# A change to a kernel

A Trainium2 kernel in raw Bass. Each change is traced through the code before it is run; then its result is given, and at the end why.

## The inputs

From the reference program:

~~~python
kernel_name = 'mk_decoder_postln_d1_seqx_r4_8337d4'
~~~

The reference program's inputs, by name, type and shape:

~~~text
x: float32 [16, 256, 256]
ctx_1024: float32 [16, 256, 256]
L0_attn_Wk: float32 [256, 256]
L0_attn_Wq: float32 [256, 256]
L0_attn_Wv: float32 [256, 256]
L0_attn_Wo: float32 [256, 256]
L0_attn_bo: float32 [256]
L0_attn_kln_g: float32 [16]
L0_attn_kln_b: float32 [16]
L0_attn_qln_g: float32 [16]
L0_attn_qln_b: float32 [16]
L0_xattn_Wq: float32 [256, 256]
L0_xattn_bq: float32 [256]
L0_xattn_Wk: float32 [256, 256]
L0_xattn_bk: float32 [256]
L0_xattn_Wv: float32 [256, 256]
L0_xattn_bv: float32 [256]
L0_xattn_Wo: float32 [256, 256]
L0_xattn_bo: float32 [256]
L0_ffn_router_w: float32 [8, 256]
L0_ffn_w1: float32 [8, 512, 256]
L0_ffn_b1: float32 [8, 512]
L0_ffn_w2: float32 [8, 256, 512]
L0_ffn_b2: float32 [8, 256]
~~~

## The kernel

This version passes the check below. Parts that the changes do not touch are left out, as marked.

~~~python
from contextlib import ExitStack
from itertools import count as counting
import numpy as np
import concourse.bass as bass
from concourse import mybir
F32 = mybir.dt.float32
BF16 = mybir.dt.bfloat16
I32 = mybir.dt.int32
ALU = mybir.AluOpType
ACT = mybir.ActivationFunctionType
AX = mybir.AxisListType
P = 128
B, T, E, H = 16, 256, 256, 16
D = E // H
NT = T // P
KC = E // P
N = B * T
NE, F, TOPK = 8, 512, 2
FC = F // P
EPS = 1e-5
GRP = 4
NG = H // GRP
PADDED = 32
MASKED = -1e30
LOWEST = -3e38
MAGIC = 0x5F3759DF - 2 ** 31
REGION = N + P
PADS = NE * REGION
ROW = 272
COL_CW, COL_ID = E, E + NE
TILES = (TOPK * N + NE * (P - 1)) // P + 1
TILES += TILES % 2
LNB = 4
BLOCKS = 2 * B
QK_AT, V_AT, SQUARE_AT, VAR_AT, CHAIN_AT, SCALE_AT = 0, 2, 2, 3, 4, 5
TURN_Q01, TURN_K01, TURN_Q23, TURN_K23 = 6, 7, 7, 9
SCORE_AT, MAXT_AT, EXP_AT, WEIGH_AT = 8, 12, 13, 14
OUT_AT, PROJECT_AT, LN_AT = 18, 19, 21
ROUTE_AT = 25
QUARTERS = 4 * (BLOCKS - 1) + ROUTE_AT + 5
BATCHES = {B + 3: 4, B + 7: 4, B + 11: 4, B + 13: 2, B + 14: 1, B + 15: 1}
ROUTED = 8
def block_at(q, at):
    n, rest = divmod(q - at, 4)
    return n if rest == 0 and 0 <= n < BLOCKS else None
def group_at(q, at):
    u = q - at
    return divmod(u, NG) if 0 <= u < NG * BLOCKS else None
def crossed(n):
    return n >= B
def ring_places():
    jobs = []
    def place(name, n, only=True):
        if n is not None and only:
            jobs.append((name, n))
    for q in range(QUARTERS):
        r = q % 4
        if r == 0:
            place("maxT", block_at(q, MAXT_AT))
            n = block_at(q, QK_AT)
            place("x1T", n, n is not None and crossed(n))
        elif r == 1:
            n = block_at(q, ROUTE_AT)
            place("x2T", n, n is not None and crossed(n))
            place("k23", block_at(q, TURN_K23))
        elif r == 2:
            place("o0", block_at(q, OUT_AT))
        else:
            place("onT", block_at(q, PROJECT_AT))
        place("pv", group_at(q, WEIGH_AT))
        if r == 0:
            place("qk0", block_at(q, QK_AT))
        elif r == 1:
            place("qk1", block_at(q, QK_AT + 1))
            n = block_at(q, ROUTE_AT)
            place("logits", n, n is not None and crossed(n))
        elif r == 2:
# ... lines 78 to 84 left out
            n = block_at(q, ROUTE_AT + 2)
            place("rank", n, n in BATCHES)
    return {job: i for i, job in enumerate(jobs)}
RING = ring_places()
class Signal:
    def __init__(self, sem, n, first=0):
        self.sem, self.n, self.first = sem, n, first
    def after(self, b, k=None):
        return (b - self.first) * self.n + (self.n if k is None else k)
    def begun(self, b, k=None):
        v = self.after(b, k)
        return not isinstance(v, int) or v > 0
    def counter(self, b):
        k = [0]
        def count():
            k[0] += 1
            return self.after(b, k[0])
        return count
class Paired:
    def __init__(self, sems, n):
        self.sems, self.n = sems, n
    def after(self, b, p):
        return (b - p) * (self.n // 2) + self.n
def rsqrt_steps(dve, sem, count, v, hv, y, t0, t1):
    dve.tensor_scalar(t0.bitcast(I32), v.bitcast(I32), 1, None, ALU.logical_shift_right).then_inc(sem, 1)
    dve.wait_ge(sem, count())
    dve.tensor_scalar(y.bitcast(I32), t0.bitcast(I32), -1.0, float(MAGIC), ALU.mult, ALU.add).then_inc(sem, 1)
    dve.wait_ge(sem, count())
    for _ in range(3):
        dve.tensor_tensor(t0, y, y, ALU.mult).then_inc(sem, 1)
        dve.wait_ge(sem, count())
        dve.tensor_tensor(t1, t0, hv, ALU.mult).then_inc(sem, 1)
        dve.wait_ge(sem, count())
        dve.scalar_tensor_tensor(out=y, in0=t1, scalar=1.5, in1=y, op0=ALU.subtract, op1=ALU.mult
                                 ).then_inc(sem, 1)
        dve.wait_ge(sem, count())
def decoder_block(nc, x, xT, ctxT, wqk_self, wv_self, wo_self, wq_x, wk_x, wv_x, wo_x, bo_self, bo_x,
                  gains, shifts, bq_x, bk_x, bv_x, rope, router, w1, b1, w2, b2, consts, tables, out):
    acc_dram = nc.dram_tensor("acc_dram", (N + P, E), F32, kind="Internal").ap()
    xs_dram = nc.dram_tensor("xs_dram", (PADS + P, ROW), F32, kind="Internal").ap()
    with ExitStack() as ctx:
        def sb(name, shape, dt=F32):
            return ctx.enter_context(nc.sbuf_tensor(name, shape, dt))
        def sem(name):
            return ctx.enter_context(nc.semaphore(name))
        def signal(name, n, first=0):
            return Signal(sem(name), n, first)
        def paired(name, n):
            return Paired([sem(f"{name}_{p}") for p in range(2)], n)
        def apart(eng):
            eng.sem_inc(passed, 1)
        ident = sb("ident", [P, P])
        identb = sb("identb", [P, P], BF16)
        maskb = sb("maskb", [P, P], BF16)
        trib = sb("trib", [P, P], BF16)
        onesb = sb("onesb", [P, P], BF16)
        small = sb("small", [P, 256])
        w_qk = sb("w_qk", [P, KC, 2 * E])
        w_v = sb("w_v", [P, KC, E])
        w_o = sb("w_o", [P, KC, E])
        wx_q = sb("wx_q", [P, KC, E])
        wx_k = sb("wx_k", [P, KC, E])
        wx_v = sb("wx_v", [P, KC, E])
        wx_o = sb("wx_o", [P, KC, E])
        bo = sb("bo", [P, 2, E])
        gv = sb("gv", [P, 4])
        cs = sb("cs", [P, 2, NT, 2, D])
        rb = sb("rb", [P, NT, 2 * E])
        rw = sb("rw", [P, KC, NE])
        w2s = sb("w2s", [P, FC, NE, E])
        rows_all = sb("rows_all", [P, N // P, ROW])
        big = sb("big", [P, KC * NE * F])
        qkT = big[:, 0:6144].rearrange("p (b q g t) -> p b q g t", b=3, q=2, g=NG)
        pad = big[:, 6144:8192].rearrange("p (t q h d) -> p t q h d", t=NT, q=2, h=H)
        w1s = big[:].rearrange("p (c e f) -> p c e f", c=KC, e=NE)
        pT = sb("pT", [P, 2, GRP, NT * T])
        vaug = sb("vaug", [P, 4, NT, H, PADDED])
        oT = sb("oT", [P, 2, NG, T])
        qkn = sb("qkn", [P, 2, NT, 2 * E])
        sq = sb("sq", [P, NT, 2 * E])
        xin = sb("xin", [P, 2, KC, T])
        xb = sb("xb", [P, 2, NT, E])
        x1T = sb("x1T", [P, KC, T])
        x2T = sb("x2T", [P, KC, T])
        on = sb("on", [P, NT, E])
        onT = sb("onT", [P, KC, T])
        y = sb("y", [P, NT, E])
        part = sb("part", [P, 2, 3, GRP, NG])
        nmaxT = sb("nmaxT", [H, T])
        rec = sb("rec", [P, NT, H])
        bst = sb("bst", [P, LNB, 6])
        vv = sb("vv", [P, 4 + 64])
        chain = sb("chain", [P, 4, 4 + 64])
        shift = sb("shift", [P, NT])
        lg = sb("lg", [P, ROUTED, NE])
        lg2 = sb("lg2", [P, ROUTED, NE])
        top = sb("top", [P, 2, ROUTED])
        first = sb("first", [P, 2, ROUTED])
        rev = sb("rev", [P, NE])
        oh = sb("oh", [P, ROUTED, TOPK, NE])
        sel = sb("sel", [P, ROUTED, TOPK, NE])
        ohb = sb("ohb", [P, ROUTED + 1, NE], BF16)
        rank = sb("rank", [P, ROUTED, NE])
        carry = sb("carry", [P, NE])
        posf = sb("posf", [P, ROUTED * TOPK])
        posi = sb("posi", [P, 2, ROUTED * TOPK], I32)
        prob = sb("prob", [P, ROUTED, TOPK])
        odds = sb("odds", [P, 3, ROUTED])
        zrow = sb("zrow", [P, ROW])
        cnt = sb("cnt", [P, 8, NE])
        cnti = sb("cnti", [P, 2, NE], I32)
        tbl = sb("tbl", [P, 2, TILES])
        tbli = sb("tbli", [P, 2, TILES], I32)
        rowid = sb("rowid", [P, 2, 1], I32)
        meta = sb("meta", [P, 2, NE + 1])
        mv = sb("mv", [P, LNB, 2])
        ls = sb("ls", [P, 5, LNB])
        b1s = vaug[:].rearrange("p a t h d -> p (a t h d)").rearrange("p (e f) -> p e f", e=NE)
        pflat = pT[:].rearrange("p u h t -> p (u h t)")
        b2s = pflat[:, 0:NE * E].rearrange("p (e f) -> p e f", e=NE)
        lnx = pflat[:, NE * E:2 * NE * E].rearrange("p (a n e) -> p a n e", a=2, n=LNB)
        oflat = oT[:].rearrange("p u g t -> p (u g t)")
        rows = oflat[:, 0:2 * ROW].rearrange("p (a e) -> p a e", a=2)
        xsT = oflat[:, 544:544 + 2 * E].rearrange("p (a e) -> p a e", a=2)
        ye = oflat[:, 1056:1056 + 2 * E].rearrange("p (a e) -> p a e", a=2)
        hpre = qkn[:, 0]
        hact = qkn[:, 1]
        hT = sq[:]
        cst = pflat[:, 0:3 * P].rearrange("p (a t) -> p a t", a=3)
        bqk = pflat[:, 512:512 + 2 * E].rearrange("p (q e) -> p q e", q=2)
        bv = pflat[:, 1024:1024 + E]
        bvT = pflat[:, 1280:1280 + E].rearrange("p (c t) -> p c t", c=KC)
        gb = pflat[:, 1536:1536 + 2 * NT * 2 * D].rearrange("p (a t q d) -> p a t q d", a=2, t=NT, q=2)
        gp = pflat[:, 1792:1792 + 4 * P].rearrange("p (j i d) -> p j i d", j=4, i=GRP)
        turned_bias = pflat[:, 2304:2304 + 2 * E].rearrange("p (q e) -> p q e", q=2)
        wm = pflat[:, 2816:2816 + 64]
        PS = ctx.enter_context(nc.psum_tensor("PS", [P, 4096], F32))
        def bank(k):
            return PS[:, k * 512:(k + 1) * 512]
        S_BANK, ST_BANK = (2, 3, 0, 1), (2, 3, 4, 5)
        S_HALF, ST_HALF = (PS[:, 1024:2048], PS[:, 0:1024]), (PS[:, 1024:2048], PS[:, 2048:3072])
        passed = sem("passed")
        early_in, late_in = sem("early_in"), sem("late_in")
        ident_ready, centered = sem("ident_ready"), sem("centered")
        init_link, pool_ready = sem("init_link"), sem("pool_ready")
        gp_ready, gp_pe, gv_ready = sem("gp_ready"), sem("gp_pe"), sem("gv_ready")
        bvT_pe, bvT_ready = sem("bvT_pe"), sem("bvT_ready")
        vbias_pe, bo_ready, bias_link = sem("vbias_pe"), sem("bo_ready"), sem("bias_link")
        xin_in, xb_in = paired("xin_in", 16), paired("xb_in", 16)
        ring_filled = [sem("ring_filled_0"), sem("ring_filled_1")]
        ring_drained = [sem("ring_drained_0"), sem("ring_drained_1")]
        squared, head_var = sem("squared"), sem("head_var")
        chain_link, scaled = sem("chain_link"), sem("scaled")
        rope_link, summed, roped = sem("rope_link"), sem("summed"), sem("roped")
        scores_pe, max_a, max_b = sem("scores_pe"), sem("max_a"), sem("max_b")
        combined, max_in = sem("combined"), sem("max_in")
        scoresT_pe, exp_a, exp_b = sem("scoresT_pe"), sem("exp_a"), sem("exp_b")
        masked = sem("masked")
        rec_ready = sem("rec_ready")
        xb_ready, y_link = sem("xb_ready"), sem("y_link")
        shift_ready, row_ready = sem("shift_ready"), sem("row_ready")
        x2_out = sem("x2_out")
        router_link, gap_ready, odds_ready = sem("router_link"), sem("gap_ready"), sem("odds_ready")
        hot_ready, cw_ready, rank_ready = sem("hot_ready"), sem("cw_ready"), sem("rank_ready")
        place_ready = sem("place_ready")
        scattered = [sem("scattered_0"), sem("scattered_1")]
        moe_in, biases_in = sem("moe_in"), sem("biases_in")
        table_link = signal("table_link", 20)
        table_ready = sem("table_ready")
        pads_out = sem("pads_out")
        pads_scattered = sem("pads_scattered")
        rows_in = paired("rows_in", 16)
        meta_ready = signal("meta_ready", 1)
        xsT_pe, xsT_ready = signal("xsT_pe", 1), signal("xsT_ready", 1)
        h_pe, hpre_ready, hact_ready = signal("h_pe", 1), signal("hpre_ready", 1), signal("hact_ready", 1)
        hT_pe, hT_ready = signal("hT_pe", 1), signal("hT_ready", 1)
        y_pe, ye_link = signal("y_pe", 1), signal("ye_link", 3)
        added = signal("added", 16)
        ln_in, ln_out = paired("ln_in", 16), signal("ln_out", 16)
        ln_link, ln_ready = signal("ln_link", 2 * LNB + 2 + 11), signal("ln_ready", LNB)
        N_EARLY, N_LATE, N_POOL = 2, 16, 6
        iota8 = small[:, 0:8]
        iota8_region = small[:, 8:16]
        pcol = small[:, 16:17]
        idcol = small[:, 17:18]
        jrow = small[:, 32:32 + TILES]
        tri8 = small[:, 128:192].rearrange("p (e f) -> p e f", e=NE)
        assert 32 + TILES <= 128
        def bc(ap, n):
            return ap.unsqueeze(len(ap.shape)).to_broadcast(list(ap.shape) + [n])
        def ring_slot(job):
            return bank(6 + RING[job] % 2)
        def filled_by(job):
            return ring_filled[RING[job] % 2]
        def drained_by(job):
            return ring_drained[RING[job] % 2]
        def await_room(pe, job):
            if RING[job] >= 2:
                pe.wait_ge(drained_by(job), RING[job] // 2)
        def await_filled(eng, job):
            eng.wait_ge(filled_by(job), RING[job] // 2 + 1)
        def await_drained(eng, job):
            eng.wait_ge(drained_by(job), RING[job] // 2 + 1)
        def tile_rows(n, t):
            return rows_all[:, (n % B) * NT + t, 0:E]
        def batch_tiles(last):
            k = BATCHES[last]
            return NT * k, (last - k + 1 - B) * NT
        def batch_of(n):
            return min(last for last in BATCHES if last >= n)
        def batch_index(last):
            return sorted(BATCHES).index(last)
        def scattered_by(j):
            return 16 * TOPK * NT * sum(BATCHES[last] for last in sorted(BATCHES)[j % 2:j + 1:2])
        def over_tiles(step, loop):
            step(0, None, 0)
            step(1, 0, 1)
            step(2, 1, 0)
            with loop(1, TILES // 2 - 1) as i:
                step(2 * i + 1, 2 * i, 1)
                step(2 * i + 2, 2 * i + 1, 0)
            step(TILES - 1, TILES - 2, 1)
            step(None, TILES - 1, 0)
        def over_ln(step, loop):
            step(0, 0)
            step(1, 1)
            with loop(1, N // P // LNB // 2) as i:
                step(2 * i, 0)
                step(2 * i + 1, 1)
        def expert_of(eng, j):
            return eng.value_load(tbli[0:1, 0, bass.ds(j, 1)], min_val=0, max_val=NE - 1)
        block = ctx.enter_context(nc.Block())
        @block.sync
        def _(sp):
            def load_xin(n):
                if n is None:
                    return
                if n >= 2:
                    await_filled(sp, ("v", n - 2))
                src = (ctxT if crossed(n) else xT).rearrange("(c p) n -> p c n", p=P)
                s = n % B
                sp.dma_start(xin[:, n % 2], src[:, :, s * T:(s + 1) * T]).then_inc(xin_in.sems[n % 2], 16)
            def load_xb(n):
                if n is None or crossed(n):
                    return
                if n >= 2:
                    await_drained(sp, ("wo", n - 2))
                src = x.rearrange("(n p) e -> p n e", p=P)
                sp.dma_start(xb[:, n % 2], src[:, n * NT:(n + 1) * NT, :]).then_inc(xb_in.sems[n % 2], 16)
            def lay_max(n):
                if n is None:
                    return
                await_drained(sp, ("maxT", n))
                for i in range(GRP):
                    sp.dma_start(qkT[PADDED * i + D:PADDED * i + D + 1, n % 3, 0],
                                 nmaxT[GRP * i:GRP * i + GRP, :]).then_inc(max_in, 16)
            def store_x2(n):
                if n is None or not crossed(n):
                    return
                sp.wait_ge(row_ready, n + 1)
                dst = acc_dram[0:N, :].rearrange("(n p) e -> p n e", p=P)
                s = n - B
                sp.dma_start(dst[:, s * NT:(s + 1) * NT, :], rows_all[:, s * NT:(s + 1) * NT, 0:E]
                             ).then_inc(x2_out, 16)
            sp.dma_start(cst, consts).then_inc(early_in, 16)
            sp.dma_start(w_qk[:], wqk_self).then_inc(early_in, 16)
            load_xin(0)
# ... lines 352 to 376 left out
            def tile(f, b, fp):
                if f is None:
                    return
                apart(sp)
                start = sp.value_load(tbli[0:1, 1, bass.ds(f, 1)], min_val=0, max_val=PADS)
                if meta_ready.begun(f - 2):
                    sp.wait_ge(meta_ready.sem, meta_ready.after(f - 2))
                apart(sp)
                if xsT_pe.begun(f - 2):
                    sp.wait_ge(xsT_pe.sem, xsT_pe.after(f - 2))
                apart(sp)
                sp.dma_start(rows[:, fp, :], xs_dram[bass.ds(start, P), :]).then_inc(rows_in.sems[fp], 16)
            over_tiles(tile, sp.Fori)
            sp.wait_ge(added.sem, added.after(TILES - 1))
            acc = acc_dram[0:N, :].rearrange("(g n p) e -> g p n e", p=P, n=LNB)
            res = out.rearrange("(g n p) e -> g p n e", p=P, n=LNB)
            n_groups = N // P // LNB
            def load_ln(g, p):
                sp.dma_start(lnx[:, p], acc[bass.ds(g, 1)].rearrange("o p n e -> (o p) n e")
                             ).then_inc(ln_in.sems[p], 16)
            def store_ln(g, p):
                sp.wait_ge(ln_ready.sem, ln_ready.after(g))
                apart(sp)
                sp.dma_start(res[bass.ds(g, 1)].rearrange("o p n e -> (o p) n e"), lnx[:, p]
                             ).then_inc(ln_out.sem, 16)
            load_ln(0, 0)
            load_ln(1, 1)
            with sp.Fori(0, n_groups // 2 - 1) as i:
                for p in range(2):
                    store_ln(2 * i + p, p)
                    sp.wait_ge(ln_out.sem, ln_out.after(2 * i + p))
                    apart(sp)
                    load_ln(2 * i + 2 + p, p)
            for p in range(2):
                store_ln(n_groups - 2 + p, p)
            sp.wait_ge(ln_out.sem, ln_out.after(n_groups - 1))
        @block.tensor
        def _(pe):
            def score(u):
                if u is None:
                    return
                n, g = u
                k = NG * n + g
                if g == 0:
                    await_drained(pe, ("q01", n))
                    await_drained(pe, ("k01", n))
                elif g == 2:
                    await_drained(pe, ("q23", n))
                    await_drained(pe, ("k23", n))
                if k >= 1:
                    pe.wait_ge(max_b, k)
                    pe.wait_ge(max_a, k)
                before = k + SCORE_AT - EXP_AT - 1
                if before >= 0:
                    pe.wait_ge(exp_a, before + 1)
                a = qkT[:, n % 3]
                cross = crossed(n)
                if not cross:
                    for i in range(GRP):
                        diagonal = bank(S_BANK[i])[:, 0:2 * T].rearrange("p (t k) -> p t k", t=2)[:, :, 0:P]
                        pe.matmul(diagonal, identb[:], maskb[:].unsqueeze(1).to_broadcast([P, NT, P]),
                                  start=True, stop=False, skip_group_check=True)
                for t in range(NT):
                    for i in range(GRP):
                        r0 = PADDED * i
                        q = a[r0:r0 + D, 0, g, t * P:(t + 1) * P]
                        if cross:
                            o = bank(S_BANK[i])[:, t * T:(t + 1) * T]
                            ins = pe.matmul(o, q, a[r0:r0 + D, 1, g, :], start=True, stop=True)
                        elif t == 0:
                            o = bank(S_BANK[i])[:, 0:P]
                            ins = pe.matmul(o, q, a[r0:r0 + D, 1, g, 0:P], start=False, stop=True,
                                            skip_group_check=True)
                        else:
                            o = bank(S_BANK[i])[:, P:P + T]
                            ins = pe.matmul(o, q, a[r0:r0 + D, 1, g, :], start=False, stop=True,
                                            skip_group_check=True)
                ins.then_inc(scores_pe, 1)
            def score_T(u, q):
                if u is None:
                    return
                n, g = u
                k = NG * n + g
                if g == 0:
                    pe.wait_ge(max_in, 64 * (n + 1))
                other = group_at(q, SCORE_AT)
                if other is not None:
                    pe.wait_ge(max_a, NG * other[0] + other[1] + 1)
                if k >= 1:
                    pe.wait_ge(exp_a, k)
                    pe.wait_ge(exp_b, k)
                a = qkT[:, n % 3]
                for kt in range(NT):
                    for i in range(GRP):
                        r0, r1 = PADDED * i, PADDED * i + D + 1
                        keys = a[r0:r1, 1, g, kt * P:(kt + 1) * P]
                        q0 = 0 if crossed(n) else kt * P
                        o = bank(ST_BANK[i])[:, kt * T:kt * T + T - q0]
                        ins = pe.matmul(o, keys, a[r0:r1, 0, g, q0:T], start=True, stop=True)
                ins.then_inc(scoresT_pe, 1)
            def weigh(u):
                if u is None:
                    return
                n, g = u
                k = NG * n + g
                job = ("pv", u)
                if g == 0:
                    await_drained(pe, ("v", n))
                if crossed(n):
                    pe.wait_ge(exp_a, k + 1)
                    pe.wait_ge(exp_b, k + 1)
                else:
                    pe.wait_ge(masked, 2 * (k + 1))
                await_room(pe, job)
                o = ring_slot(job)
                for kt in range(NT):
                    for i in range(GRP):
                        q0 = 0 if crossed(n) else kt * P
                        ins = pe.matmul(o[PADDED * i:PADDED * (i + 1), q0:T], vaug[:, n % 4, kt, GRP * g + i, :],
                                        pT[:, k % 2, i, kt * T:kt * T + T - q0],
                                        start=(kt == 0), stop=(kt == NT - 1), skip_group_check=True)
                ins.then_inc(filled_by(job), 1)
            def turn_max(n):
# ... lines 500 to 507 left out
                for t in range(NT):
                    ins = pe.transpose(ring_slot(job)[0:H, t * P:(t + 1) * P],
                                       part[:, n % 2, t].rearrange("p i g -> p (i g)"), ident[:])
                ins.then_inc(filled_by(job), 1)
            def turn_rows(job, n, s):
                pe.wait_ge(row_ready, s + 1)
                await_room(pe, job)
                for t in range(NT):
                    for c in range(KC):
                        o = (c * NT + t) * P
                        ins = pe.transpose(ring_slot(job)[:, o:o + P], tile_rows(n, t)[:, c * P:(c + 1) * P],
                                           ident[:])
                ins.then_inc(filled_by(job), 1)
            def turn_x1(n):
                if n is not None and crossed(n):
                    turn_rows(("x1T", n), n, n - B)
            def turn_x2(n):
                if n is not None and crossed(n):
                    turn_rows(("x2T", n), n, n)
# ... lines 527 to 563 left out
            def turn_qk(name, n, qk, half):
# ... lines 565 to 572 left out
                for j in range(2):
                    for t in range(NT):
                        g = 2 * half + j
                        src = pad[:, t, qk, GRP * g:GRP * (g + 1), :].rearrange("p h d -> p (h d)")
                        ins = pe.transpose(ring_slot(job)[:, j * T + t * P:j * T + (t + 1) * P], src, ident[:])
                ins.then_inc(filled_by(job), 1)
            def turn_o(n, t):
                if n is None:
                    return
                job = (("o0", "o1")[t], n)
                await_drained(pe, ("pv", (n, NG - 1)))
                await_room(pe, job)
                for g in range(NG):
                    ins = pe.transpose(ring_slot(job)[:, g * P:(g + 1) * P], oT[:, n % 2, g, t * P:(t + 1) * P],
                                       ident[:])
                ins.then_inc(filled_by(job), 1)
            def turn_on(n):
                if n is None:
                    return
                job = ("onT", n)
                await_drained(pe, ("o0", n))
                await_drained(pe, ("o1", n))
                await_room(pe, job)
                for t in range(NT):
                    for c in range(KC):
                        o = (c * NT + t) * P
                        ins = pe.transpose(ring_slot(job)[:, o:o + P], on[:, t, c * P:(c + 1) * P], ident[:])
                ins.then_inc(filled_by(job), 1)
            def project_o(n):
                if n is None:
                    return
                job = ("wo", n)
                await_drained(pe, ("onT", n))
                await_room(pe, job)
                w = wx_o if crossed(n) else w_o
                for t in range(NT):
                    for c in range(KC):
                        ins = pe.matmul(ring_slot(job)[:, t * E:(t + 1) * E], onT[:, c, t * P:(t + 1) * P],
                                        w[:, c, :], start=(c == 0), stop=(c == KC - 1))
                ins.then_inc(filled_by(job), 1)
            def rate(n):
                if n is None or not crossed(n):
                    return
                job = ("logits", n)
                await_drained(pe, ("x2T", n))
                await_room(pe, job)
                for t in range(NT):
                    for c in range(KC):
                        ins = pe.matmul(ring_slot(job)[:, t * NE:(t + 1) * NE], x2T[:, c, t * P:(t + 1) * P],
                                        rw[:, c, :], start=(c == 0), stop=(c == KC - 1))
                ins.then_inc(filled_by(job), 1)
            def count_tokens(n):
                if n not in BATCHES:
                    return
                job = ("rank", n)
                nt, _ = batch_tiles(n)
                pe.wait_ge(hot_ready, batch_index(n) + 1)
                await_room(pe, job)
                o = ring_slot(job)
                hot = ohb[:].rearrange("p j e -> p (j e)")
                pe.matmul(o[:, 0:(nt + 1) * NE], trib[:], hot[:, 0:(nt + 1) * NE], start=True, stop=False,
                          skip_group_check=True)
                for d in range(1, nt + 1):
                    ins = pe.matmul(o[:, d * NE:(nt + 1) * NE], onesb[:], hot[:, 0:(nt + 1 - d) * NE],
                                    start=False, stop=(d == nt), skip_group_check=True)
                ins.then_inc(filled_by(job), 1)
            def prepare_gains():
                pe.wait_ge(gp_ready, 1)
                for j in range(4):
                    ins = pe.transpose(bank(0)[:, j * P:(j + 1) * P], gp[:, j].rearrange("p i d -> p (i d)"),
                                       ident[:])
                ins.then_inc(gp_pe, 1)
            def prepare_bias():
                for c in range(KC):
                    ins = pe.transpose(bank(1)[:, c * P:(c + 1) * P], bv[:, c * P:(c + 1) * P], ident[:])
                ins.then_inc(bvT_pe, 1)
                pe.wait_ge(bvT_ready, 1)
                for c in range(KC):
                    ins = pe.matmul(bank(4)[:, 0:E], bvT[:, c, :], wx_o[:, c, :], start=(c == 0),
                                    stop=(c == KC - 1))
                ins.then_inc(vbias_pe, 1)
            pe.wait_ge(ident_ready, 1)
            for q in range(QUARTERS):
                r = q % 4
                score(group_at(q, SCORE_AT))
                if r == 0:
                    turn_max(block_at(q, MAXT_AT))
                    turn_x1(block_at(q, QK_AT))
                elif r == 1:
                    turn_x2(block_at(q, ROUTE_AT))
                    turn_qk("k23", block_at(q, TURN_K23), 1, 1)
                elif r == 2:
                    turn_o(block_at(q, OUT_AT), 0)
                else:
                    turn_on(block_at(q, PROJECT_AT))
                weigh(group_at(q, WEIGH_AT))
                score_T(group_at(q, EXP_AT), q)
                if r == 0:
                    project_qk(block_at(q, QK_AT), 0)
                elif r == 1:
                    project_qk(block_at(q, QK_AT + 1), 1)
                    rate(block_at(q, ROUTE_AT))
                elif r == 2:
                    project_v(block_at(q, V_AT))
                    turn_o(block_at(q, OUT_AT), 1)
                    turn_qk("q01", block_at(q, TURN_Q01), 0, 0)
                else:
                    turn_qk("k01", block_at(q, TURN_K01), 1, 0)
                    project_o(block_at(q, PROJECT_AT))
                    turn_qk("q23", block_at(q, TURN_Q23), 0, 1)
                    count_tokens(block_at(q, ROUTE_AT + 2))
                if q == 2:
                    prepare_gains()
                    prepare_bias()
            pe.wait_ge(table_ready, 2)
            pe.wait_ge(moe_in, 32)
            def moe_bank(n, p):
                return PS[:, (2 * n + p) * 512:(2 * n + p + 1) * 512]
            def tile(f, b, fp):
                bp = 1 - fp
                if f is not None:
                    pe.wait_ge(rows_in.sems[fp], rows_in.after(f, fp))
                    if xsT_ready.begun(f - 2):
                        pe.wait_ge(xsT_ready.sem, xsT_ready.after(f - 2))
                    for c in range(KC):
                        ins = pe.transpose(moe_bank(0, fp)[:, c * P:(c + 1) * P], rows[:, fp, c * P:(c + 1) * P],
                                           ident[:])
                    ins.then_inc(xsT_pe.sem, 1)
                if b is not None:
                    pe.wait_ge(hact_ready.sem, hact_ready.after(b))
                    if hT_ready.begun(b - 2):
                        pe.wait_ge(hT_ready.sem, hT_ready.after(b - 2))
                    for c in range(FC):
                        ins = pe.transpose(moe_bank(2, bp)[:, c * P:(c + 1) * P], hact[:, bp, c * P:(c + 1) * P],
                                           ident[:])
                    ins.then_inc(hT_pe.sem, 1)
                if f is not None:
# ... lines 710 to 731 left out
            def drain_maxT(n):
                if n is None:
                    return
                job = ("maxT", n)
                await_filled(act, job)
                if n >= 1:
                    act.wait_ge(max_in, 64 * n)
                act.activation(nmaxT[:], ring_slot(job)[0:H, 0:T], ACT.Copy).then_inc(drained_by(job), 1)
            def drain_x1T(n):
                if n is None or not crossed(n):
                    return
                job = ("x1T", n)
                await_filled(act, job)
                if n > B:
                    await_filled(act, ("qk1", n - 1))
                act.activation(x1T[:].rearrange("p c t -> p (c t)"), ring_slot(job), ACT.Copy
                               ).then_inc(drained_by(job), 1)
            def drain_x2T(n):
                if n is None or not crossed(n):
                    return
                job = ("x2T", n)
                await_filled(act, job)
                if n > B:
                    await_filled(act, ("logits", n - 1))
                act.activation(x2T[:].rearrange("p c t -> p (c t)"), ring_slot(job), ACT.Copy
                               ).then_inc(drained_by(job), 1)
            def drain_onT(n):
                if n is None:
                    return
                job = ("onT", n)
                await_filled(act, job)
                if n >= 1:
                    await_filled(act, ("wo", n - 1))
                act.activation(onT[:].rearrange("p c t -> p (c t)"), ring_slot(job), ACT.Copy
                               ).then_inc(drained_by(job), 1)
# ... lines 767 to 782 left out
            def drain_pv(u):
                if u is None:
                    return
                n, g = u
                job = ("pv", u)
                await_filled(act, job)
                if g == 0 and n >= 2:
                    await_filled(act, ("o1", n - 2))
                act.activation(oT[:, n % 2, g, :], ring_slot(job)[:, 0:T], ACT.Copy
                               ).then_inc(drained_by(job), 1)
            def drain_qk(n, t):
                if n is None or crossed(n):
                    return
                job = (("qk0", "qk1")[t], n)
                await_filled(act, job)
                if t == 0 and n >= 2:
                    act.wait_ge(scaled, n - 1)
                act.activation(qkn[:, n % 2, t, :], ring_slot(job), ACT.Copy).then_inc(drained_by(job), 1)
# ... lines 801 to 827 left out
            def square(n):
                if n is None or crossed(n):
                    return
                await_drained(act, ("qk0", n))
                await_drained(act, ("qk1", n))
                if n >= 1:
                    act.wait_ge(head_var, n)
                act.activation(sq[:].rearrange("p t e -> p (t e)"), qkn[:, n % 2].rearrange("p t e -> p (t e)"),
                               ACT.Square, scale=float(D) ** -0.5).then_inc(squared, 1)
            def normalise(n):
                if n is None:
                    return
                act.wait_ge(shift_ready, n + 1)
                for t in range(NT):
                    ins = act.activation(tile_rows(n, t), y[:, t, :], ACT.Identity, bias=shift[:, t:t + 1],
                                         scale=chain[:, 2, 2 + t:3 + t])
                ins.then_inc(row_ready, 1)
            def exp_gap(n):
                if n not in BATCHES:
                    return
                nt, _ = batch_tiles(n)
                act.wait_ge(gap_ready, batch_index(n) + 1)
                act.activation(odds[:, 1, 0:nt], odds[:, 0, 0:nt], ACT.Exp).then_inc(odds_ready, 1)
            for q in range(QUARTERS):
                r = q % 4
                if r == 0:
                    drain_maxT(block_at(q, MAXT_AT))
                    drain_x1T(block_at(q, QK_AT))
                elif r == 1:
                    drain_x2T(block_at(q, ROUTE_AT))
                    drain_turned("k23", block_at(q, TURN_K23), 1, 1)
                elif r == 3:
                    drain_onT(block_at(q, PROJECT_AT))
                drain_pv(group_at(q, WEIGH_AT))
                weights(group_at(q, EXP_AT), 0)
                weights(group_at(q, EXP_AT), 1)
                if r == 0:
                    drain_qk(block_at(q, QK_AT), 0)
                elif r == 1:
                    drain_qk(block_at(q, QK_AT + 1), 1)
                    normalise(block_at(q, LN_AT))
                elif r == 2:
                    drain_v(block_at(q, V_AT))
                    drain_turned("q01", block_at(q, TURN_Q01), 0, 0)
                    square(block_at(q, SQUARE_AT))
                else:
                    drain_turned("k01", block_at(q, TURN_K01), 1, 0)
                    drain_turned("q23", block_at(q, TURN_Q23), 0, 1)
                    exp_gap(block_at(q, ROUTE_AT + 2))
            act.wait_ge(table_ready, 2)
            def tile(f, b, fp):
                if f is None:
                    return
                act.wait_ge(xsT_pe.sem, xsT_pe.after(f))
                if h_pe.begun(f - 2):
                    act.wait_ge(h_pe.sem, h_pe.after(f - 2))
                act.activation(xsT[:, fp], PS[:, fp * 512:fp * 512 + E], ACT.Copy
                               ).then_inc(xsT_ready.sem, 1)
                act.wait_ge(hpre_ready.sem, hpre_ready.after(f))
                if hT_pe.begun(f - 2):
                    act.wait_ge(hT_pe.sem, hT_pe.after(f - 2))
                act.activation(hact[:, fp], hpre[:, fp], ACT.Gelu).then_inc(hact_ready.sem, 1)
            over_tiles(tile, act.Fori)
        @block.vector
        def _(dve):
            dve.wait_ge(early_in, 16 * N_EARLY)
            dve.tensor_copy(ident[:], cst[:, 0, :]).then_inc(ident_ready, 1)
            n_init = counting(1)
            heads = w_qk[:].rearrange("p c (h d) -> p (c h) d", d=D)
            dve.tensor_reduce(wm, heads, AX.X, ALU.add).then_inc(init_link, 1)
            dve.wait_ge(init_link, next(n_init))
            dve.scalar_tensor_tensor(out=heads, in0=bc(wm, D), scalar=-1.0 / D, in1=heads, op0=ALU.mult,
                                     op1=ALU.add).then_inc(centered, 1)
            dve.tensor_copy(identb[:], cst[:, 0, :])
            dve.tensor_copy(maskb[:], cst[:, 1, :])
            dve.tensor_copy(trib[:], cst[:, 2, :])
            dve.memset(onesb[:], 1.0)
            dve.memset(ohb[:], 0.0)
            dve.memset(rows_all[:, :, COL_CW:], 0.0)
            dve.memset(gp, 0.0).then_inc(init_link, 1)
            dve.wait_ge(init_link, next(n_init))
            dve.wait_ge(late_in, 16 * N_LATE)
            for a in range(2):
                src = gb[:, a, 0].unsqueeze(2).to_broadcast([P, 2, GRP, D])
                dve.tensor_scalar(gp[:, 2 * a:2 * a + 2, :, 0:D], src, float(E) ** -0.25, None, ALU.mult
                                  ).then_inc(init_link, 1)
                dve.wait_ge(init_link, next(n_init))
            dve.memset(gp[:, 1, :, D:D + 1], 1.0).then_inc(gp_ready, 1)
            dve.tensor_scalar(rev[:], iota8, -1.0, float(NE), ALU.mult, ALU.add)
            dve.tensor_copy(carry[:], iota8_region)
            dve.tensor_scalar(rows_all[:, :, COL_ID], jrow[:, 0:N // P], float(P), pcol, ALU.mult, ALU.add
                              ).then_inc(init_link, 1)
            dve.wait_ge(init_link, next(n_init))
            def prepare():
                dve.wait_ge(gp_pe, 1)
                dve.tensor_copy(gv[:], bank(0).rearrange("p (j t) -> p j t", j=4)[:, :, 0]).then_inc(gv_ready, 1)
                dve.wait_ge(bvT_pe, 1)
                dve.tensor_copy(bvT.rearrange("p c t -> p (c t)"), bank(1)[:, 0:E]).then_inc(bvT_ready, 1)
                dve.wait_ge(vbias_pe, 1)
                dve.tensor_tensor(bo[:, 1], bank(4)[:, 0:E], bo[:, 1], ALU.add).then_inc(bo_ready, 1)
            n_chain, n_rope, n_y, n_rec, n_route = (counting(1) for _ in range(5))
            def maxima(u, half):
                if u is None:
                    return
                n, g = u
                if half == 0:
                    dve.wait_ge(scores_pe, NG * n + g + 1)
                    if g == 0 and n >= 2:
                        await_filled(dve, ("maxT", n - 2))
                src = S_HALF[half].rearrange("p (i c) -> p i c", i=2)
                i0 = 2 * half
                if crossed(n):
                    dst = part[:, n % 2, 0:2, i0:i0 + 2, g].rearrange("p b i -> p i b")
                    src = src.rearrange("p i (b k) -> p i b k", b=2)
                else:
                    dst = part[:, n % 2, :, i0:i0 + 2, g].rearrange("p b i -> p i b")
                    src = src[:, :, 0:P + T].rearrange("p i (b k) -> p i b k", b=3)
                dve.tensor_reduce(dst, src, AX.X, ALU.max, negate=True).then_inc((max_a, max_b)[half], 1)
            def combine(n):
                if n is None or crossed(n):
                    return
                dve.wait_ge(max_a, NG * (n + 1))
                dve.wait_ge(max_b, NG * (n + 1))
                dve.tensor_tensor(part[:, n % 2, 1], part[:, n % 2, 1], part[:, n % 2, 2], ALU.min
                                  ).then_inc(combined, 1)
            def columns(normed, ended):
                lo = 2 if ended is not None else 4
                hi = 4 + 64 if normed is not None and not crossed(normed) else 4
                return (lo, hi) if hi > lo else None
            def newton(c):
                hv, yy, t0, t1 = chain[:, 1, c], chain[:, 2, c], chain[:, 3, c], chain[:, 0, c]
                dve.tensor_tensor(t0, yy, yy, ALU.mult).then_inc(chain_link, 1)
                dve.wait_ge(chain_link, next(n_chain))
                dve.tensor_tensor(t1, t0, hv, ALU.mult).then_inc(chain_link, 1)
                dve.wait_ge(chain_link, next(n_chain))
                dve.scalar_tensor_tensor(out=yy, in0=t1, scalar=1.5, in1=yy, op0=ALU.subtract, op1=ALU.mult
                                         ).then_inc(chain_link, 1)
                dve.wait_ge(chain_link, next(n_chain))
# ... lines 966 to 986 left out
            def end_rsqrt(normed, ended):
                at = columns(normed, ended)
                if at is None:
                    return
                c = slice(*at)
                newton(c)
                newton(c)
                if ended is not None:
                    dve.scalar_tensor_tensor(out=shift[:], in0=vv[:, 0:2], scalar=-1.0, in1=chain[:, 2, 2:4],
                                             op0=ALU.mult, op1=ALU.mult).then_inc(shift_ready, 1)
# ... lines 997 to 1008 left out
            def variances(n):
                if n is None or crossed(n):
                    return
                dve.wait_ge(squared, n + 1)
                if n >= 1:
                    dve.wait_ge(scaled, n)
                dve.tensor_reduce(vv[:, 4:], sq[:].rearrange("p t (h d) -> p (t h) d", d=D), AX.X, ALU.add
                                  ).then_inc(head_var, 1)
            def rotate(n, t):
# ... lines 1018 to 1033 left out
                def table(j, lo, hi):
                    return cs[:, j, t, :, lo:hi].unsqueeze(2).to_broadcast([P, 2, H, hi - lo])
                dve.tensor_tensor(a, src, table(0, 0, D), ALU.mult)
                dve.tensor_tensor(s[:, :, :, 0:h], src[:, :, :, h:D], table(1, 0, h), ALU.mult)
                dve.tensor_tensor(s[:, :, :, h:D], src[:, :, :, 0:h], table(1, h, D), ALU.mult
                                  ).then_inc(drained_by(job), 1)
            def divide(n, t):
# ... lines 1041 to 1043 left out
                await_filled(dve, job)
                m = ring_slot(job).rearrange("p (h d) -> p h d", d=PADDED)
                dve.reciprocal(rec[:, t, :], m[:, :, D]).then_inc(rec_ready, 1)
                dve.wait_ge(rec_ready, next(n_rec))
# ... lines 1048 to 1051 left out
            def residual(n):
                if n is None:
                    return
                job = ("wo", n)
                await_filled(dve, job)
                dve.wait_ge(xb_ready, n + 1)
                if n >= 1:
                    dve.wait_ge(row_ready, n)
                dve.tensor_tensor(y[:], ring_slot(job).rearrange("p (t e) -> p t e", t=NT), xb[:, n % 2],
                                  ALU.add).then_inc(drained_by(job), 1)
            def moments_of(n):
                if n is None:
                    return
                await_drained(dve, ("wo", n))
                for t in range(NT):
                    dve.bn_stats(bst[:, t, :], y[:, t, :]).then_inc(y_link, 1)
                    dve.wait_ge(y_link, next(n_y))
                for t in range(NT):
                    dve.bn_aggr(vv[:, t:t + 3:2], bst[:, t, :]).then_inc(y_link, 1)
                    dve.wait_ge(y_link, next(n_y))
# ... lines 1072 to 1082 left out
            def best(src, k, nt):
                rev_t = rev[:].unsqueeze(1).to_broadcast([P, nt, NE])
                hit = sel[:, 0:nt, 0, :]
                dve.tensor_reduce(top[:, k, 0:nt], src, AX.X, ALU.max).then_inc(router_link, 1)
# ... lines 1087 to 1096 left out
            def choose_first(n):
                if n not in BATCHES:
                    return
                nt, _ = batch_tiles(n)
                best(lg[:, 0:nt, :], 0, nt)
# ... lines 1102 to 1135 left out
            def take_ranks(n):
# ... lines 1137 to 1142 left out
                dve.tensor_tensor(rank[:, 0:nt, :], o[:, 0:nt, :],
                                  carry[:].unsqueeze(1).to_broadcast([P, nt, NE]), ALU.add).then_inc(router_link, 1)
                dve.wait_ge(router_link, next(n_route))
                dve.tensor_tensor(carry[:], o[:, nt, :], carry[:], ALU.add).then_inc(drained_by(job), 1)
# ... lines 1147 to 1209 left out
            w88 = sq[:].rearrange("p t e -> p (t e)")[:, 0:NE * NE].rearrange("p (a b) -> p a b", a=NE)
            dve.tensor_tensor(w88, tri8, cnt[:, 2].unsqueeze(1).to_broadcast([P, NE, NE]), ALU.mult
                              ).then_inc(table_link.sem, 1)
            dve.wait_ge(table_link.sem, count())
# ... lines 1214 to 1222 left out
            def every_j(ap):
                return ap.unsqueeze(1).to_broadcast([P, TILES, NE])
            dve.tensor_tensor(wj[0], every_j(cnt[:, 3]), bc(jrow, NE), ALU.is_le).then_inc(table_link.sem, 1)
            dve.wait_ge(table_link.sem, count())
# ... lines 1227 to 1308 left out
        def _(pool):
# ... lines 1310 to 1318 left out
            def prepare_rope():
                h = D // 2
                for t in range(NT):
# ... lines 1322 to 1324 left out
                    def table(j, lo, hi):
                        return cs[:, j, t, :, lo:hi].unsqueeze(2).to_broadcast([P, 2, H, hi - lo])
                    pool.tensor_tensor(r4, b4, table(0, 0, D), ALU.mult)
                    pool.tensor_tensor(s4[:, :, :, 0:h], b4[:, :, :, h:D], table(1, 0, h), ALU.mult)
# ... lines 1329 to 1336 left out
            def add_bias(n):
# ... lines 1338 to 1346 left out
                else:
                    pool.wait_ge(xb_in.sems[n % 2], 16 * (n // 2 + 1))
                    src = xb[:, n % 2]
                pool.tensor_tensor(xb[:, n % 2], src, bo[:, int(crossed(n))].unsqueeze(1).to_broadcast([P, NT, E]),
                                   ALU.add).then_inc(xb_ready, 1)
            def sum_turn(n, t):
                if n is None or not crossed(n):
                    return
                await_drained(pool, (("qk0", "qk1")[t], n))
                pool.tensor_tensor(qkn[:, n % 2, t], qkn[:, n % 2, t], sq[:, t], ALU.add).then_inc(summed, 1)
            def lay_out(n):
                if n is None or not crossed(n):
                    return
                pool.wait_ge(summed, 2 * (n - B + 1))
                await_filled(pool, ("k23", n - 1))
                for t in range(NT):
                    ins = pool.tensor_tensor(pad[:, t, :, :, 0:D].rearrange("p q h d -> p (q h) d"),
                                             qkn[:, n % 2, t].rearrange("p (h d) -> p h d", d=D),
                                             rb[:, t].rearrange("p (h d) -> p h d", d=D), ALU.add)
                ins.then_inc(roped, 1)
            def mask(u, half):
                if u is None or crossed(u[0]):
                    return
                k = NG * u[0] + u[1]
                pool.wait_ge((exp_a, exp_b)[half], k + 1)
                d = pT[:, k % 2, 2 * half:2 * half + 2, 0:P + T].rearrange("p i (b q) -> p i b q", b=3)[:, :, 0:3:2]
                pool.affine_select(d, d, [[0, 2], [0, 2], [1, P]], ALU.is_ge, 0.0, base=0, channel_multiplier=-1
                                   ).then_inc(masked, 1)
# ... lines 1375 to 1428 left out
def shape_constants():
    ident = np.eye(P, dtype=np.float32)
    later = np.triu(np.ones((P, P), np.float32), 1)
    cst = np.stack([ident, later * np.float32(MASKED), later], axis=1)
    small = np.zeros((P, 256), np.float32)
    small[:, 0:8] = np.arange(NE)
# ... lines 1435 to 1445 left out
    rope = np.concatenate([rope * np.float32(D ** -0.5), rope], axis=3)
    return cst, small, np.ascontiguousarray(rope)
def kernel(**inputs):
    import concourse.bacc as bacc
    from concourse.bass_utils import run_bass_kernel_spmd
    a = {k: np.asarray(v) for k, v in inputs.items()}
    def rows_of(w):
        return w.reshape(-1, P, w.shape[1]).transpose(1, 0, 2)
    def spread(v):
        return np.broadcast_to(v, (P,) + v.shape)
    def qk(q, k):
        return np.broadcast_to(np.stack([q, k]), (P, NT, 2, D))
    cst, small, rope = shape_constants()
    arrays = {
        "x": a["x"].reshape(N, E),
# ... lines 1461 to 1481 left out
        "b2": spread(a["L0_ffn_b2"]),
        "consts": cst,
        "tables": small,
    }
    arrays = {k: np.ascontiguousarray(v) for k, v in arrays.items()}
    nc = bacc.Bacc("TRN2", target_bir_lowering=False, num_devices=1)
    args = [nc.dram_tensor(k, v.shape, mybir.dt.from_np(v.dtype), kind="ExternalInput").ap()
            for k, v in arrays.items()]
    args.append(nc.dram_tensor("result", (N, E), F32, kind="ExternalOutput").ap())
# ... lines 1491 to 1494 left out
~~~

## The check

Each version is built for the chip and then run in the instruction-level simulator with its race detector on. The run must end, and the outputs must be finite and agree with the reference within bounds. A version can fail by a data race, a semaphore race, a deadlock, NaN or inf, wrong values, a read of memory that it has not written, or a refusal by the build. The simulator fills memory that was never written with NaN and refuses most reads of bytes that still belong to an earlier tile. The race detector takes semaphore waits and drains, with what follows from them, as order. Queue order serves between TensorE's matmuls and transposes, except in the row-tile case below; on another engine it does not order a compute instruction's write after an earlier compute instruction's read, whatever the distance. It also counts as data races, when nothing orders them, two engines on one PSUM bank and 32-partition quadrant, reads included; two matmuls from different row tiles of one tiling mode into one bank and quadrant; and two Pool instructions in which different Q7 cores both read or both write the same 16 partitions, the cores being counted from each operand's start partition. A wait on an engine's compute instruction covers its earlier compute instructions. Most reads of SBUF or PSUM bytes last written under another tensor's name are refused, padding included.

## Change 1, to the kernel above

~~~diff
--- before.py
+++ after.py
@@ -21,6 +21,7 @@
 GRP = 4
 NG = H // GRP
 PADDED = 32
+STRIPS = P // PADDED
 MASKED = -1e30
 LOWEST = -3e38
 MAGIC = 0x5F3759DF - 2 ** 31
@@ -135,7 +136,7 @@
             eng.sem_inc(passed, 1)
         ident = sb("ident", [P, P])
         identb = sb("identb", [P, P], BF16)
-        maskb = sb("maskb", [P, P], BF16)
+        strips = sb("strips", [P, STRIPS, P], BF16)
         trib = sb("trib", [P, P], BF16)
         onesb = sb("onesb", [P, P], BF16)
         small = sb("small", [P, 256])
@@ -218,6 +219,7 @@
         gp = pflat[:, 1792:1792 + 4 * P].rearrange("p (j i d) -> p j i d", j=4, i=GRP)
         turned_bias = pflat[:, 2304:2304 + 2 * E].rearrange("p (q e) -> p q e", q=2)
         wm = pflat[:, 2816:2816 + 64]
+        columns4 = pflat[:, 3072:3072 + 4 * P].rearrange("p (j t) -> p j t", j=STRIPS)
         PS = ctx.enter_context(nc.psum_tensor("PS", [P, 4096], F32))
         def bank(k):
             return PS[:, k * 512:(k + 1) * 512]
@@ -226,6 +228,7 @@
         passed = sem("passed")
         early_in, late_in = sem("early_in"), sem("late_in")
         ident_ready, centered = sem("ident_ready"), sem("centered")
+        mask_laid, mask_pe, mask_ready = sem("mask_laid"), sem("mask_pe"), sem("mask_ready")
         init_link, pool_ready = sem("init_link"), sem("pool_ready")
         gp_ready, gp_pe, gv_ready = sem("gp_ready"), sem("gp_pe"), sem("gv_ready")
         bvT_pe, bvT_ready = sem("bvT_pe"), sem("bvT_ready")
@@ -432,10 +435,15 @@
                 a = qkT[:, n % 3]
                 cross = crossed(n)
                 if not cross:
-                    for i in range(GRP):
-                        diagonal = bank(S_BANK[i])[:, 0:2 * T].rearrange("p (t k) -> p t k", t=2)[:, :, 0:P]
-                        pe.matmul(diagonal, identb[:], maskb[:].unsqueeze(1).to_broadcast([P, NT, P]),
-                                  start=True, stop=False, skip_group_check=True)
+                    if k == 0:
+                        pe.wait_ge(mask_ready, 1)
+                    for j in range(STRIPS):
+                        for i in range(GRP):
+                            r0, r1 = PADDED * i, PADDED * (i + 1)
+                            diagonal = bank(S_BANK[i])[:, 0:2 * T].rearrange("p (t k) -> p t k", t=2)
+                            pe.matmul(diagonal[:, :, PADDED * j:PADDED * (j + 1)], strips[r0:r1, j, :],
+                                      identb[r0:r1, r0:r1].unsqueeze(1).to_broadcast([PADDED, NT, PADDED]),
+                                      start=(j == 0), stop=False, skip_group_check=True)
                 for t in range(NT):
                     for i in range(GRP):
                         r0 = PADDED * i
@@ -652,6 +660,10 @@
                                     stop=(c == KC - 1))
                 ins.then_inc(vbias_pe, 1)
             pe.wait_ge(ident_ready, 1)
+            pe.wait_ge(mask_laid, 1)
+            for j in range(STRIPS):
+                ins = pe.transpose(bank(5)[:, j * P:(j + 1) * P], columns4[:, j, :], ident[:])
+            ins.then_inc(mask_pe, 1)
             for q in range(QUARTERS):
                 r = q % 4
                 score(group_at(q, SCORE_AT))
@@ -893,15 +905,20 @@
             dve.wait_ge(early_in, 16 * N_EARLY)
             dve.tensor_copy(ident[:], cst[:, 0, :]).then_inc(ident_ready, 1)
             n_init = counting(1)
+            for i in range(GRP):
+                ins = dve.tensor_copy(columns4[:, :, PADDED * i:PADDED * (i + 1)],
+                                      cst[:, 1, :].rearrange("p (j m) -> p j m", j=STRIPS))
+            ins.then_inc(mask_laid, 1)
             heads = w_qk[:].rearrange("p c (h d) -> p (c h) d", d=D)
             dve.tensor_reduce(wm, heads, AX.X, ALU.add).then_inc(init_link, 1)
             dve.wait_ge(init_link, next(n_init))
             dve.scalar_tensor_tensor(out=heads, in0=bc(wm, D), scalar=-1.0 / D, in1=heads, op0=ALU.mult,
                                      op1=ALU.add).then_inc(centered, 1)
             dve.tensor_copy(identb[:], cst[:, 0, :])
-            dve.tensor_copy(maskb[:], cst[:, 1, :])
             dve.tensor_copy(trib[:], cst[:, 2, :])
             dve.memset(onesb[:], 1.0)
+            dve.wait_ge(mask_pe, 1)
+            dve.tensor_copy(strips[:].rearrange("p j q -> p (j q)"), bank(5)).then_inc(mask_ready, 1)
             dve.memset(ohb[:], 0.0)
             dve.memset(rows_all[:, :, COL_CW:], 0.0)
             dve.memset(gp, 0.0).then_inc(init_link, 1)
~~~

### Trace

**Step 1. The hunks.**
- `STRIPS = P // PADDED` = 4.
- `maskb` [P,128] bf16 becomes `strips` [P,4,128] bf16.
- `columns4` is a new view of `pflat[:, 3072:3584]`, inside `pT`.
- Semaphores `mask_laid`, `mask_pe` and `mask_ready` are added.
- `score`: four K=128 mask matmuls become sixteen K=32 matmuls into banks `S_BANK` = (2,3,0,1), after a `mask_ready` wait at k == 0.
- PE prologue: four transposes into bank 5, then `mask_pe`.
- DVE prologue: four copies into `columns4`, then `mask_laid`. The `maskb` copy goes. A `mask_pe` wait and a bank 5 to `strips` copy come in.

**Step 2. Is the mask value right?** `cst[:, 1, :]` is `later * MASKED`, so M[q,k] = -1e30 for k > q. The copies give `columns4[q, j, 32i+c]` = M[q, 32j+c] for i = 0..3. The transpose puts `columns4[q, j, r]` at bank 5 [r, 128j+q], and the final copy gives `strips[32i+c, j, q]` = M[q, 32j+c].
In `score` the stationary operand is `strips[r0:r1, j, :]` (32 rows, 128 columns) and the moving operand is `identb[r0:r1, r0:r1]`, a 32x32 identity repeated NT times. The output is out[q, t, c] = `strips[r0+c, j, q]` = M[q, 32j+c], at columns 32j..32j+31. For j = 0 that is keys 0..31, for j = 2 keys 64..95, for j = 3 keys 96..127. The old matmul gave the same M[q,k]. -1e30 becomes bf16 through one cast, as before, and each sum has one nonzero term.

**Step 3. Columns and accumulation bits.** The view splits 512 columns into two blocks of 256, and each j writes 32j..32j+31 and 256+32j..256+32j+31. Together the four strips cover 0..127 and 256..383, the old footprint. Could `start=(j == 0)` leave later strips adding onto stale data? The Trainium skill's PSUM page says `first_mm` clears the bits of the whole 2 KiB bank in each written quadrant, and a matmul without it overwrites where the bit is clear. M = 128 writes all four quadrants. After j = 0 only columns 0..31 and 256..287 are set; j = 1, 2 and 3 hit clear columns and overwrite.
The scores follow with `start=False`: t = 0 adds on 0..127. For t = 1, columns 128..255 have clear bits and are overwritten, and 256..383 are added onto the mask. Keys 128..255 of t = 1 fall on 256..383, which is the diagonal. No partial sum is cleared, since no later `start=True` falls in that bank within this call.

**Step 4. Row tiles.** Mask matmuls now sit in row tile i, no longer on the whole array. Do two row tiles meet in one bank? For i = 0..3 the banks are 2, 3, 0, 1, one per i. The scores use `a[r0:r0 + D...]` at partition 32i, the same row tile and bank. `score_T` uses (2,3,4,5): bank 2 with i = 0 and bank 3 with i = 1, again the same pairing. Banks 0 and 1 get no other 32-row tile in the printed score code. The prologue's writes into banks 0 and 1 are full-height transposes, hence not a different row tile of the same mode, and TensorE queue order serves. Both operands start at partition 32i, and both are bf16.

**Step 5. Readers of the score banks.** The waits on `max_b`, `max_a` (k) and `exp_a` (before+1) stand ahead of `if not cross`, so they precede all sixteen matmuls. At k = 1 both maxima waits are for 1. At k = 5 `before` = 4 + 5 - 4 - 1... corrected: k + 8 - 13 - 1 = -1 for k = 5, and k = 6 gives 0 and waits for `exp_a` 1. `scores_pe` still fires on the last score matmul, which completes after the mask matmuls. For k = 127..255 crossed blocks begin at k = 64 (n = 16), where the mask branch is skipped.

**Step 6. `identb` and `strips` before first read.** The first `score` with work is q = 8. `prepare_gains` at q = 2 waits for `gp_ready`, whose increment follows the `identb` copy and the `strips` copy on DVE. `mask_ready` also follows `identb`. Both are closed by `pe.wait_ge(mask_ready, 1)`.

**Step 7. Prologue cycle?** DVE waits for `early_in` 32, writes `ident`, then the four copies, and raises `mask_laid`. PE waits for `ident_ready` and `mask_laid`, transposes, and raises `mask_pe`. Nothing between those on DVE depends on PE: `init_link` is DVE's own. DVE then waits for `mask_pe` 1, copies, and raises `mask_ready`. PE meets its `gp_ready` wait only after its transposes. Each new semaphore has one increment, and `next(n_init)` numbering is unchanged because the new copies do not touch `init_link`.

**Step 8. Bank 5.** Four [128,128] fp32 outputs fill 512 columns, exactly one bank, from fp32 `columns4` and fp32 `ident`. DVE reads after `mask_pe`, which sits on the last transpose. The next printed writer is `score_T` with i = 3 at q = 13, after PE has passed `mask_ready` at q = 8, so the DVE read is done. Early printed PE work uses ring banks 6 and 7, then banks 0, 1 and 4 for gains and bias. The left-out parts of `project_qk`, `scale_heads` and the Pool prologue cannot be checked for bank 5.

**Step 9. `columns4` memory.** `pT` has 2*4*512 = 4096 elements, and the range 3072..3583 fits. Named neighbours end at 2880 (`wm`, 2816..2879), and `turned_bias` ends at 2816. Each j row of `columns4` is filled at 0:32, 32:64, 64:96 and 96:128, so the transposes read no unwritten byte. The range lies in half 1 of `pT`, first written by `weights` for k = 1. The exponentials consume score_T banks published by `scoresT_pe`, whose increment comes after the transposes; the wait itself is in left-out lines of `weights`. `lnx` and `b2s` come much later. All views carry the name `pT`. Some of `prepare_rope` is left out too, so a scratch view there is not guessed at.

**Step 10. Legality and space.** DVE copies PSUM fp32 to SBUF bf16 with one PSUM input. The four copies have [P,4,32] on both sides. Space: summing the printed tensors gives 51486 words = 205944 bytes before. Growth is 1024 - 256 = 768, giving 206712 against about 208 KiB. Even 31 bytes of rounding on each of about sixty tensors stays below the limit. Semaphores stay near 81. No printed line still uses `maskb`.

**Step 11. Forecast.** No fault followed from any place. The riskiest new access is the K=32 strip matmul into a score bank; it closes through `start=(j == 0)` with disjoint columns and one bank per row tile in `S_BANK[i]`. The bank 5 read closes with `dve.wait_ge(mask_pe, 1)` and `pe.wait_ge(mask_ready, 1)`. What remains is unseen lines that might touch bank 5 or the new `pT` range. A pass is forecast.

Verdict before the run: it passes the check (chance of passing: 87 in 100).

### Result

The version passed the check. It also gave the right result on a Trainium2 chip.

## Why change 1 passed

A near version failed with a data race:

~~~text
PsumBankConflict: PSUM bank conflict (core 0): PE WRITE(PS) and the earlier PE WRITE(PS) both use PSUM bank 2, partitions 0-31, and nothing orders them: the earlier instruction is PE instruction #38 and engine PE is only synchronized with PE instructions through #33. PSUM collision: two Tensor Engine matmuls from different row tiles (stationary operands at SBUF partitions 0 and 32, tiling mode 32x128) write the same PSUM bank quadrant (partitions 0-127 and 0-127) without ordering. The PE array runs different row tiles of one tiling mode concurrently; on trn2 this is NRT error 1004 (PSUM_COLLISION) at 4 or more fp32 columns per matmul and silently wrong sums at 1-2 columns.
[cut]
~~~

From that version to this one (the hunks that bear on the fault; 5 others are left out):

~~~diff
--- before.py
+++ after.py
@@ -436,11 +438,10 @@
                     if k == 0:
                         pe.wait_ge(mask_ready, 1)
-                    for j in range(GRP):
+                    for j in range(STRIPS):
                         for i in range(GRP):
-                            k0 = PADDED * ((i + j) % GRP)
-                            k1 = k0 + PADDED
-                            strips = bank(S_BANK[i])[:, 0:2 * T].rearrange("p (t k) -> p t k", t=2)[:, :, k0:k1]
-                            pe.matmul(strips, maskT[k0:k1, :],
-                                      identb[k0:k1, k0:k1].unsqueeze(1).to_broadcast([PADDED, NT, PADDED]),
+                            r0, r1 = PADDED * i, PADDED * (i + 1)
+                            diagonal = bank(S_BANK[i])[:, 0:2 * T].rearrange("p (t k) -> p t k", t=2)
+                            pe.matmul(diagonal[:, :, PADDED * j:PADDED * (j + 1)], strips[r0:r1, j, :],
+                                      identb[r0:r1, r0:r1].unsqueeze(1).to_broadcast([PADDED, NT, PADDED]),
                                       start=(j == 0), stop=False, skip_group_check=True)
                 for t in range(NT):
@@ -660,5 +661,8 @@
                 ins.then_inc(vbias_pe, 1)
             pe.wait_ge(ident_ready, 1)
-            pe.transpose(bank(5)[:, 0:P], cst[:, 1, :], ident[:]).then_inc(mask_pe, 1)
+            pe.wait_ge(mask_laid, 1)
+            for j in range(STRIPS):
+                ins = pe.transpose(bank(5)[:, j * P:(j + 1) * P], columns4[:, j, :], ident[:])
+            ins.then_inc(mask_pe, 1)
             for q in range(QUARTERS):
                 r = q % 4
@@ -902,4 +906,8 @@
             dve.tensor_copy(ident[:], cst[:, 0, :]).then_inc(ident_ready, 1)
             n_init = counting(1)
+            for i in range(GRP):
+                ins = dve.tensor_copy(columns4[:, :, PADDED * i:PADDED * (i + 1)],
+                                      cst[:, 1, :].rearrange("p (j m) -> p j m", j=STRIPS))
+            ins.then_inc(mask_laid, 1)
             heads = w_qk[:].rearrange("p c (h d) -> p (c h) d", d=D)
             dve.tensor_reduce(wm, heads, AX.X, ALU.add).then_inc(init_link, 1)
~~~

The riskiest point is sixteen K=32 matmuls writing four score banks. The message gives the rule: two matmuls from different row tiles of one tiling mode into one bank and quadrant need ordering. The Trainium skill's PSUM page agrees, and queue order does not serve there.

The near version took `k0 = PADDED * ((i + j) % GRP)` for both operands but kept `bank(S_BANK[i])`. For i = 0, bank 2 received strips from partitions 0, 32, 64 and 96 in turn. The message names bank 2 and stationary partitions 0 and 32, which fits j = 0 and j = 1 (the pair of loop trips is likely; the message gives only #38 and #33).

Here `r0, r1 = PADDED * i, PADDED * (i + 1)` fixes the row tile by i, so banks 2, 3, 0, 1 each get one row tile. The later score matmuls use the same `r0`, and `score_T` keeps bank 2 with i = 0 and bank 3 with i = 1.

The mask data must therefore exist on every 32-partition group. The four copies into `columns4[:, :, PADDED * i:PADDED * (i + 1)]` and the transposes put strip j on all four. `start=(j == 0)` clears the bank's bits once, and later strips overwrite their own clear columns.

The trace in hindsight. The forecast was right. Step 4 decided it: one bank per row tile i, in the mask matmuls, the scores and `score_T`. Step 3 closed the accumulation bits. Step 5 has one false range: "For k = 127..255 crossed blocks begin at k = 64" should read k = 64..127, since 32 blocks of 4 groups end at k = 127. The space sum (51486 words, 206712 bytes after) and the 81 semaphores recount correctly. Steps 8 and 9 left open unprinted use of bank 5 and of the `columns4` range, including `weights` and `prepare_rope`; the pass shows no clash there in the simulated run.

To carry over. When a full-height matmul is split into 32-row matmuls, list the row tile (operand start partition) against the PSUM bank for every loop trip and for the neighbouring matmuls; within one tiling mode, each bank and quadrant should see one row tile unless something other than TensorE queue order separates them.
